# Attention-weight transpose moved from the Tensor engine to 32×32 Vector-engine transposes, with the score layout regrouped by token pair

A Trainium2 kernel in raw Bass, reviewed for correctness before it was run.

## The reference

~~~python
import numpy as np
import jax
import jax.numpy as jnp
def _softmax(x, axis=-1):
    return jax.nn.softmax(x, axis=axis)
def _gelu(x):
    return jax.nn.gelu(x, approximate=True)
def _silu(x):
    return jax.nn.silu(x)
def _sigmoid(x):
    return jax.nn.sigmoid(x)
def _layernorm(x, axis=-1, eps=1e-05):
    m = jnp.mean(x, axis=axis, keepdims=True)
    v = jnp.var(x, axis=axis, keepdims=True)
    return (x - m) / jnp.sqrt(v + eps)
def _scatter_add(tgt, idx, src, axis=0):
    return tgt.at[idx].add(src)
def _segment_sum(src, seg, n):
    return jax.ops.segment_sum(src, seg, n)
kernel_name = 'mk_adj_resnorm_d1_adj_r2_e5d22d'
def setup_inputs(seed: int=0):
    np.random.seed(seed)
    _w = jnp.asarray
    def _rec_inputs():
        import jax
        import jax.numpy as jnp
        _gk = jax.random.key(seed)
        x = 0.0002141 + 1 * jax.random.normal(jax.random.fold_in(_gk, 1), (128, 64, 384), jnp.float32)
        _a = jax.random.bernoulli(jax.random.fold_in(_gk, 2), 0.125, (128, 64, 64))
        _a = jnp.logical_or(_a, jnp.swapaxes(_a, -1, -2))
        _a = jnp.logical_or(_a, jnp.eye(64, dtype=bool))
        adj = _a.astype(jnp.int32)
        return (x, adj)
    x, adj = _rec_inputs()
    def _L0_gnn_setup():
        import jax, jax.numpy as jnp
        import numpy as np
        B, S, HID, DEP, DS, NTYPES = (8, 128, 384, 64, 384, 45)
        NEG = -1000000000.0
        key = jax.random.key(seed)
        ks = jax.random.split(key, 10)
        sc = lambda fan_in: 1.0 / np.sqrt(fan_in)
        return {'h': jax.random.normal(ks[0], (B, S, HID), dtype=jnp.float32), 'dep_type_matrix': jax.random.randint(ks[1], (B, S, S), 0, NTYPES), 'dep_emb_table': jax.random.normal(ks[2], (NTYPES, DEP), dtype=jnp.float32), 'W1_w': jax.random.normal(ks[3], (HID + DEP, DS), dtype=jnp.float32) * sc(HID + DEP), 'W1_b': jnp.zeros((DS,), dtype=jnp.float32), 'W2_w': jax.random.normal(ks[4], (HID + DEP, DS), dtype=jnp.float32) * sc(HID + DEP), 'W2_b': jnp.zeros((DS,), dtype=jnp.float32), 'gcn_w': jax.random.normal(ks[5], (HID, HID), dtype=jnp.float32) * sc(HID), 'gcn_b': jnp.zeros((HID,), dtype=jnp.float32), 'Wo_w': jax.random.normal(ks[6], (DS, HID), dtype=jnp.float32) * sc(DS), 'Wo_b': jnp.zeros((HID,), dtype=jnp.float32)}
    _L0_gnn_all = _L0_gnn_setup()
    _L0_gnn_in = {k: v for k, v in _L0_gnn_all.items() if k in ('dep_emb_table', 'W1_w', 'W1_b', 'W2_w', 'W2_b', 'gcn_w', 'gcn_b', 'Wo_w', 'Wo_b')}
    del _L0_gnn_all
    return {'x': x, 'adj': adj, 'L0_gnn_dep_emb_table': _L0_gnn_in['dep_emb_table'], 'L0_gnn_W1_w': _L0_gnn_in['W1_w'], 'L0_gnn_W1_b': _L0_gnn_in['W1_b'], 'L0_gnn_W2_w': _L0_gnn_in['W2_w'], 'L0_gnn_W2_b': _L0_gnn_in['W2_b'], 'L0_gnn_gcn_w': _L0_gnn_in['gcn_w'], 'L0_gnn_gcn_b': _L0_gnn_in['gcn_b'], 'L0_gnn_Wo_w': _L0_gnn_in['Wo_w'], 'L0_gnn_Wo_b': _L0_gnn_in['Wo_b']}
def reference(x, adj, L0_gnn_dep_emb_table, L0_gnn_W1_w, L0_gnn_W1_b, L0_gnn_W2_w, L0_gnn_W2_b, L0_gnn_gcn_w, L0_gnn_gcn_b, L0_gnn_Wo_w, L0_gnn_Wo_b):
    import jax
    import jax.numpy as jnp
    def _L0_gnn_ref(h, dep_type_matrix, dep_emb_table, W1_w, W1_b, W2_w, W2_b, gcn_w, gcn_b, Wo_w, Wo_b):
        import jax, jax.numpy as jnp
        import numpy as np
        B, S, HID, DEP, DS, NTYPES = (8, 128, 384, 64, 384, 45)
        NEG = -1000000000.0
        adj = dep_type_matrix != 0
        dep_emb = dep_emb_table[dep_type_matrix]
        hi_t = jnp.einsum('bid,de->bie', h, W1_w[:HID])[:, :, None, :] + jnp.einsum('bijd,de->bije', dep_emb, W1_w[HID:]) + W1_b
        hj_t = jnp.einsum('bjd,de->bje', h, W2_w[:HID])[:, None, :, :] + jnp.einsum('bijd,de->bije', dep_emb, W2_w[HID:]) + W2_b
        relevance = jnp.sum(hi_t * hj_t, axis=-1)
        masked = jnp.where(adj, relevance, NEG)
        A = jax.nn.softmax(masked, axis=2)
        h_syn = h
        for _ in range(1):
            aggregated = jnp.einsum('bij,bjd->bid', A, h_syn)
            h_syn = jax.nn.relu(aggregated @ gcn_w + gcn_b)
        return h_syn @ Wo_w + Wo_b
    x = _layernorm(x + _L0_gnn_ref(x, adj, L0_gnn_dep_emb_table, L0_gnn_W1_w, L0_gnn_W1_b, L0_gnn_W2_w, L0_gnn_W2_b, L0_gnn_gcn_w, L0_gnn_gcn_b, L0_gnn_Wo_w, L0_gnn_Wo_b), axis=-1)
    return x
_drawn_inputs = setup_inputs
def setup_inputs(seed=0):
    import zlib
    import numpy as np
    out = dict(_drawn_inputs(seed))
    spreads = {'L0_gnn_W1_b': (0.0, 0.1),
     'L0_gnn_W2_b': (0.0, 0.1),
     'L0_gnn_gcn_b': (0.0, 0.1),
     'L0_gnn_Wo_b': (0.0, 0.1)}
    factors = {}
    for name, (base, spread) in spreads.items():
        noise = np.random.default_rng([zlib.crc32(name.encode()), seed]).standard_normal(out[name].shape)
        drawn = base * np.exp(spread * noise) if base else spread * noise
        out[name] = jnp.asarray(drawn.astype(out[name].dtype))
    for name, factor in factors.items():
        out[name] = (out[name] * factor).astype(out[name].dtype)
    return out
~~~

## The kernel before

This version passed the check below.

Parts that the change does not touch are left out, as marked.

~~~python
from contextlib import ExitStack
import concourse.bass as bass
from concourse import mybir
F32 = mybir.dt.float32
F32R = mybir.dt.float32r
I32 = mybir.dt.int32
ALU = mybir.AluOpType
ACT = mybir.ActivationFunctionType
AX_X = mybir.AxisListType.X
AX_XY = mybir.AxisListType.XY
P = 128
NEG = 1.0e9
EPS = 1e-5
WARM_UP = 384, 384, 192
def gnn_layernorm_kernel(nc, x, x_t, adj, adj_t, edge, biases, w1_t, w2_t, gcn_w, wo_w, wo_b, out):
    HID, TOKENS = x_t.shape
    NODES = adj.shape[2]
    EDIM, NTYPES = edge.shape[0], edge.shape[1] - 2 * HID
    C = HID // P
    PAIRS = 4
    GT = PAIRS * P
    GROUPS = TOKENS // GT
    HALVES = PAIRS // 2
    MIX = PAIRS * NODES
    LAST = GROUPS - 1
    assert 2 * NODES == P and GROUPS % 2 == 0 and GROUPS >= 4
    x_rows = x.rearrange("b n d -> (b n) d").rearrange("(g q p) d -> g p q d", q=PAIRS, p=P)
    out_rows = out.rearrange("b n d -> (b n) d").rearrange("(g q p) d -> g p q d", q=PAIRS, p=P)
    xt_cols = x_t.rearrange("(c p) (g t) -> g p c t", p=P, t=GT)
    adj_rows = adj.rearrange("(g e n) i j -> g e i n j", e=2, n=PAIRS)
    x_pair = x.rearrange("b n d -> (b n) d").rearrange("(m p) d -> m p d", p=P)
    out_pair = out.rearrange("b n d -> (b n) d").rearrange("(m p) d -> m p d", p=P)
    xt_pair = x_t.rearrange("(c p) (m t) -> m p c t", p=P, t=P)
    adj_pair = adj.rearrange("b i j -> (b i) j").rearrange("(m p) j -> m p j", p=P)
    adjt_pair = adj_t.rearrange("b j i -> (b j) i").rearrange("(m p) i -> m p i", p=P)
    with ExitStack() as ctx:
        def sb(name, shape, dt=F32):
            return ctx.enter_context(nc.sbuf_tensor(name, shape, dt))
        def sem(name):
            return ctx.enter_context(nc.semaphore(name))
        xt_hi = sb("xt_hi", [P, 2, C, GT], F32R)
        xt_lo = sb("xt_lo", [P, 2, C, GT], F32R)
        wo_hi = sb("wo_hi", [P, C, HID], F32R)
        wo_lo = sb("wo_lo", [P, C, HID], F32R)
        z_hi = sb("z_hi", [P, C, GT], F32R)
# ... lines 46 to 52 left out
        gcn_lo = sb("gcn_lo", [P, C, HID], F32R)
        ident = sb("ident", [P, P])
        w1t_sb = sb("w1t_sb", [P, C, HID])
        w2t_sb = sb("w2t_sb", [P, C, HID + 1])
# ... lines 57 to 119 left out
        banks = ctx.enter_context(nc.psum_tensor("banks", [P, 8, 512], F32))
        bank = [banks[:, i, :] for i in range(8)]
        score = bank[0]
        GEMM_BANK = [bank[2], bank[3], bank[1]]
        PROJ_BANK = bank[4:7]
        PROJ1_BANK = bank[1:4]
        M_BANK = bank[4:7]
        U_BANK = bank[7]
        C_BANK = bank[3]
        C_WIDTH = 32
        WARM_BANK = bank[3]
        MIX_BANK = ((4, 4, 6), (5, 5, 7))
        BLOCKS = 0, 2, 1
        K_AT = C * NODES
# ... lines 134 to 179 left out
        wo_lo_ready = sem("wo_lo_ready")
        xhi = sem("xhi")
        xlo = sem("xlo")
        negm = sem("negm")
        xb = sem("xb")
        proj_mm = sem("proj_mm")
        gt_ready = sem("gt_ready")
        score_mm = sem("score_mm")
        gemm_mm = sem("gemm_mm")
        mix_part = sem("mix_part")
        xu_ready = sem("xu_ready")
        srow_ready = sem("srow_ready")
        masked = sem("masked")
        expd = sem("expd")
        normed = sem("normed")
        turn_mm = sem("turn_mm")
        at_ready = sem("at_ready")
        mix_begun = sem("mix_begun")
        mix_mm = sem("mix_mm")
        zhi = sem("zhi")
        zlo = sem("zlo")
        hshi = sem("hshi")
        less_ready = sem("less_ready")
        hslo = sem("hslo")
        out_mm = sem("out_mm")
        added = sem("added")
        statd = sem("statd")
        aggrd = sem("aggrd")
        veps_ready = sem("veps_ready")
        rstd_ready = sem("rstd_ready")
        y_ready = sem("y_ready")
# ... lines 211 to 284 left out
        STORES = [HALVES * (GROUPS // 2), HALVES * (GROUPS // 2 - 1) + PAIRS]
        block = ctx.enter_context(nc.Block())
        @block.sync
        def _(sp):
            def load_adj(g, slot):
                for e in range(2):
                    sp.dma_start(adj_sb[e * NODES:(e + 1) * NODES, slot], adj_rows[g][e]).then_inc(adj_loaded[slot], 16)
            sp.dma_start(w2t_sb[:, 0, 0:HID], w2_t[0:P]).then_inc(w12_loaded[0], 16)
            sp.dma_start(w2e_sb, edge[:, NTYPES + HID:]).then_inc(edge_loaded[1], 16)
            for slot in range(2):
                sp.sem_inc(stored[slot], 1)
            for c in range(1, C):
                sp.dma_start(w2t_sb[:, c, 0:HID], w2_t[c * P:(c + 1) * P]).then_inc(w12_loaded[c], 16)
            sp.dma_start(xt_sb[:, 0, :, 0:GT // 2], xt_cols[0][:, :, 0:GT // 2]).then_inc(xt0_loaded, 16)
            sp.dma_start(xt_sb[:, 0, :, GT // 2:GT], xt_cols[0][:, :, GT // 2:GT]).then_inc(xt_loaded[0], 16)
            sp.dma_start(xt_sb[:, 1], xt_cols[1]).then_inc(xt_loaded[1], 16)
            sp.dma_start(x_sb[:, 0], x_rows[0]).then_inc(x_loaded[0], 16)
            load_adj(0, 0)
# ... lines 303 to 309 left out
            def body(g, par):
# ... lines 311 to 313 left out
                if before(g, GROUPS - 2):
                    sp.wait_ge(score_mm, g + 1)
                    sp.wait_ge(xlo, g + 1)
                    sp.dma_start(xt_sb[:, par], xt_cols[g + 2]).then_inc(xt_loaded[par], 16)
                    sp.wait_ge(masked, 3 * (g + 1))
                    sp.wait_ge(adjmax, g + 1)
# ... lines 320 to 334 left out
                for h in range(HALVES):
                    sp.wait_ge(y_ready, HALVES * (g - 2) + h + 1)
                    sp.dma_start(out_rows[g - 2][:, 2 * h:2 * h + 2], y_sb[:, par, 2 * h:2 * h + 2]).then_inc(stored[par], 16)
                sp.wait_ge(stored[par], 1 + 16 * HALVES * half(g, par))
                sp.dma_start(y_sb[:, par], x_rows[g]).then_inc(y_loaded[par], 16)
            run(sp, body)
            for q in range(PAIRS - 1):
                if q < HALVES:
                    sp.wait_ge(y_end, q + 5)
                else:
                    sp.wait_ge(y_ready, HALVES * (LAST - 2) + q - 1)
                sp.dma_start(out_rows[LAST][:, q], y_home(LAST, 1)[:, q]).then_inc(stored[1], 16)
            again = is_general(sp)
            for slot in range(2):
                sp.wait_ge(stored[slot], 1 + 16 * STORES[slot])
            with sp.If(again):
                sp.sem_inc(pair_stored, 1)
                with sp.Fori(0, TOKENS // P) as n:
                    sp.wait_ge(pair_stored, 1 + 16 * n)
                    sp.dma_start(xt_sb[:, 0, :, 0:P], xt_pair[n]).then_inc(pair_xt_loaded, 16)
                    sp.dma_start(x_sb[:, 0, 0, :], x_pair[n]).then_inc(pair_x_loaded, 16)
                    sp.dma_start(adj_sb[:, 0, 0, :], adj_pair[n]).then_inc(pair_adj_loaded, 16)
# ... lines 357 to 361 left out
        def _(pe):
            def three(acc, a_hi, a_lo, b_hi, b_lo, first, last):
                pe.matmul(acc, a_hi, b_hi, start=first, stop=False)
                pe.matmul(acc, a_hi, b_lo, start=False, stop=False)
                return pe.matmul(acc, a_lo, b_hi, start=False, stop=last)
            def proj(g, par, into=PROJ_BANK, parts=range(C * C)):
                for part in parts:
                    f, c = part // C, part % C
                    fs = slice(f * P, (f + 1) * P)
                    mm = three(into[f][:, 0:GT], m_hi[:, c, fs], m_lo[:, c, fs],
                               xt_hi[:, par, c, :], xt_lo[:, par, c, :], c == 0, c == C - 1)
                    if c == C - 1:
                        mm.then_inc(proj_mm, 1)
            def score_stage(g, par):
                pe.wait_ge(gt_ready, C * (g + 1))
                for n in range(PAIRS):
                    for c in range(C):
                        for e in range(2):
                            q, h = HALVES * e + n // 2, n % 2
                            ts = slice(q * P + h * NODES, q * P + (h + 1) * NODES)
                            mm = pe.matmul(score[e * NODES:(e + 1) * NODES, n * NODES:(n + 1) * NODES],
                                           gt_sb[:, c, ts], xt_sb[:, par, c, ts], start=(c == 0), stop=(c == C - 1))
                mm.then_inc(score_mm, 1)
            def gemm(g):
                for f in range(C):
                    fs = slice(f * P, (f + 1) * P)
                    if static(g, LAST):
                        pe.wait_ge(added, PAIRS * (g - 1))
                    elif not (static(g, 0) or static(g, LAST - 1) and f == C - 1):
                        pe.wait_ge(added, PAIRS * (g - 1) + f + 2)
                    for n, c in enumerate(BLOCKS):
                        if f == 0:
                            pe.wait_ge(zlo, C * g + n + 1)
                        mm = three(gemm_bank(g)[f][:, 0:GT], gcn_hi[:, c, fs], gcn_lo[:, c, fs],
                                   z_hi[:, c, :], z_lo[:, c, :], n == 0, n == C - 1)
                    mm.then_inc(gemm_mm, 1)
            def turned(q):
                at = q % HALVES * P + q // HALVES * NODES
                return slice(at, at + NODES)
            def turn(g):
                pe.wait_ge(normed, 2 * (g + 1))
                for v in range(HALVES):
                    mm = pe.transpose(score[:, v * P:(v + 1) * P],
                                      weights[:, 2 * v:2 * v + 2, :].rearrange("p h n -> p (h n)"), ident[:])
                mm.then_inc(turn_mm, 1)
            def mix(g, par):
                pe.wait_ge(at_ready, g + 1)
                if static(g, 0):
                    pe.wait_ge(gt_ready, C)
                elif not static(g, LAST):
                    pe.wait_ge(gt_ready, C * (g + 2))
                pe.sem_inc(mix_begun, 1)
                def pass_of(*streams):
                    for q in range(PAIRS):
                        for f, h in streams:
                            at = MIX * (f % 2)
                            rows = slice(h * NODES, (h + 1) * NODES)
                            for e in range(2):
                                mm = pe.matmul(
                                    bank[MIX_BANK[h][f]][e * NODES:(e + 1) * NODES, at + q * NODES:at + (q + 1) * NODES],
                                    x_sb[rows, par, q, f * P + e * NODES:f * P + (e + 1) * NODES],
                                    at_sb[rows, turned(q)], start=True, stop=True)
                    return mm
                pass_of((0, 1), (0, 0))
                pass_of((1, 1), (1, 0)).then_inc(mix_part, 1)
                pass_of((2, 1), (2, 0)).then_inc(mix_mm, 1)
            def out(g, q):
                if q < HALVES or static(g, LAST):
                    pe.wait_ge(hslo, C * (g + 1))
                if static(g, LAST) and q < HALVES:
                    pe.wait_ge(added, PAIRS * (g - 1) + q + 1)
                elif q == PAIRS - 1 and static(g, LAST - 2):
                    pe.wait_ge(hslo, C * (g + 1) + 1)
                elif q == PAIRS - 1 and before(g, LAST - 2):
                    pe.wait_ge(added, PAIRS * g + 1)
                ts = slice(q * P, (q + 1) * P)
                high, low = hs_home(g)
                for n, c in enumerate(BLOCKS):
                    mm = three(out_bank(g, q)[:, 0:HID], high[:, c, ts], low[:, c, ts], wo_hi[:, c, :], wo_lo[:, c, :],
                               n == 0, n == C - 1)
                mm.then_inc(out_mm, 1)
            def warm(n):
                pe.matmul(WARM_BANK[:, 0:n], zero[:].to_broadcast([P, P]), zero[:].to_broadcast([P, n]),
                          start=True, stop=True)
            pe.wait_ge(warm_zero, 1)
            for n in WARM_UP:
                warm(n)
            def m_stage(c):
                pe.wait_ge(w12_loaded[c], 32)
                for d in range(C):
                    mm = pe.matmul(M_BANK[d][:, 0:HID + 1], w1t_sb[:, c, d * P:(d + 1) * P], w2t_sb[:, c, :],
                                   start=(c == 0), stop=(c == C - 1))
                    if c == C - 1:
                        mm.then_inc(m_mm, 1)
            def r_stage(d):
                for c in range(C):
# ... lines 458 to 468 left out
            for c in range(C):
                mm = pe.matmul(C_BANK[:, 2 * c * C_WIDTH:2 * (c + 1) * C_WIDTH], edge_sb[:, NTYPES + c * P:NTYPES + (c + 1) * P],
                               pair, start=True, stop=True)
            mm.then_inc(c_mm, 1)
            pe.wait_ge(c2_ready, 2)
            for d in range(C):
                for e in range(2):
                    at = d * P + e * NODES
                    pe.matmul(M_BANK[d][e * NODES:(e + 1) * NODES, HID:HID + 1], w1t_sb[:, 0, at:at + NODES],
                              c2_sb[:, 0:1], start=False, stop=False)
            m_stage(1)
# ... lines 480 to 484 left out
            pe.wait_ge(ones_ready, 1)
            pe.matmul(score[:, K_AT:K_AT + C], ones[:].to_broadcast([P, P]), c12_sb[:],
                      start=True, stop=True).then_inc(rk_mm, 1)
            pe.wait_ge(m_lo_ready, C)
            pe.wait_ge(u_sb_ready, 1)
            pe.wait_ge(xt0_lo, C)
            pe.wait_ge(xlo, 1)
            proj(0, 0, PROJ_BANK, range(C))
            pe.wait_ge(u_diag_ready, 1)
            pe.matmul(U_BANK[:, 0:HID], ones[:].to_broadcast([P, P]), u_diag, start=True, stop=True).then_inc(u_mm, 1)
            proj(0, 0, PROJ_BANK, range(C, C * C))
            pe.wait_ge(xlo, 2)
            proj(1, 1, PROJ1_BANK, range(2))
            def body(g, par):
                if not static(g, 0):
                    mix(g - 1, 1 - par)
                score_stage(g, par)
                if static(g, 0):
                    proj(1, 1, PROJ1_BANK, range(2, C * C - 1))
                    pe.wait_ge(ident_ready, 1)
                    turn(g)
                    proj(1, 1, PROJ1_BANK, range(C * C - 1, C * C))
                    return
                if static(g, 1):
                    pe.wait_ge(gcn_lo_ready, 1)
                gemm(g - 1)
                turn(g)
                if static(g, LAST):
                    out(g - 2, 3)
                    mix(g, par)
                    out(g - 1, 0)
                    out(g - 1, 1)
                    gemm(g)
                    out(g - 1, 2)
                    out(g - 1, 3)
                    for q in range(PAIRS):
                        out(g, q)
                    return
                pe.wait_ge(xlo, g + 2)
                proj(g + 1, 1 - par)
                if static(g, 1):
                    pe.wait_ge(wo_lo_ready, 1)
# ... lines 527 to 529 left out
            pe.wait_ge(rowmax_ready, 1)
            pe.wait_ge(at_ready, GROUPS)
            pe.transpose(score[0:1, 0:P], row_max[:], ident[:]).then_inc(rowmax_mm, 1)
            with pe.If(is_general(pe)):
                for slot in range(2):
                    pe.wait_ge(stored[slot], 1 + 16 * STORES[slot])
                for n, w, emb in ((0, w1e_sb, emb1_sb), (1, w2e_sb, emb2_sb)):
                    for c in range(C):
                        mm = pe.matmul(bank[1 + n][:, c * NTYPES:(c + 1) * NTYPES], w[:, c * P:(c + 1) * P], emb,
                                       start=True, stop=True)
                mm.then_inc(c_all_mm, 1)
                pe.wait_ge(c_all_ready, 1)
                pe.wait_ge(c12_ready, 1)
# ... lines 543 to 547 left out
                for c in range(C):
                    mm = pe.matmul(bank[5][:, 0:NTYPES], ones[:].to_broadcast([P, P]), c12_all[:, c, :],
                                   start=(c == 0), stop=(c == C - 1))
                mm.then_inc(tables_mm, 1)
                pe.wait_ge(tables_ready, 1)
                with pe.Fori(0, TOKENS // P) as n:
# ... lines 554 to 560 left out
                    for acc, table in ((bank[2][:, 0:HID], gcn_sb), (bank[3][:, 0:NTYPES], u_all),
                                       (bank[4][:, 0:NTYPES], r_all)):
                        for c in range(C):
                            mm = pe.matmul(acc, xt_sb[:, 0, c, 0:P], table[:, c, :],
                                           start=(c == 0), stop=(c == C - 1))
                    mm.then_inc(pair_x_mm, 1)
                    pe.wait_ge(pair_x_ready, n + 1)
                    for c in range(C):
                        pe.matmul(score[:, 0:P], gt_sb[:, c, 0:P], xt_sb[:, 0, c, 0:P], start=(c == 0), stop=False)
                    pe.wait_ge(pair_pick, 6 * n + 3)
                    pe.matmul(score[:, 0:P], pick_r[:], ident[:], start=False, stop=True).then_inc(pair_score_mm, 1)
                    pe.wait_ge(pair_attn, n + 1)
                    pe.transpose(score[:, P:2 * P], attn[:, 0, :], ident[:]).then_inc(pair_turn_mm, 1)
                    pe.wait_ge(pair_at_ready, n + 1)
                    for f in range(C):
                        mm = pe.matmul(bank[5][:, f * P:(f + 1) * P], x_sb[:, 1, 0, f * P:(f + 1) * P],
                                       at_sb[:, 0:P], start=True, stop=True)
                    mm.then_inc(pair_mix_mm, 1)
                    pe.wait_ge(pair_hs_ready, n + 1)
                    for c in range(C):
                        mm = pe.matmul(bank[6][:, 0:HID], hs_sb[:, c, 0:P], wo_sb[:, c, :],
                                       start=(c == 0), stop=(c == C - 1))
                    mm.then_inc(pair_out_mm, 1)
        @block.scalar
        def _(act):
            act.dma_start(w1t_sb[:, 0], w1_t[0:P]).then_inc(w12_loaded[0], 16)
            act.dma_start(edge_sb[0:EDIM], edge[:, 0:NTYPES + HID]).then_inc(edge_loaded[0], 16)
            act.dma_start(bias_sb[:], biases).then_inc(bias_loaded, 16)
            for c in range(1, C):
                act.dma_start(w1t_sb[:, c], w1_t[c * P:(c + 1) * P]).then_inc(w12_loaded[c], 16)
            def split_x(g, slot):
                act.wait_ge(xt_loaded[slot], 16 * (half(g, slot) + 1))
                act.copy(xt_hi[:, slot], xt_sb[:, slot]).then_inc(xhi, 1)
            def project_out(g, of=PROJ_BANK, parts=range(C)):
                for f in parts:
                    act.wait_ge(proj_mm, C * g + f + 1)
                    act.activation(gt_sb[:, f, :], of[f][:, 0:GT], ACT.Identity,
                                   bias=r_sb[:, f:f + 1]).then_inc(gt_ready, 1)
            def row_terms(g):
                act.wait_ge(xu_ready, g + 1)
                for e in range(2):
                    for h in range(2):
                        at, of = slice(e * NODES, (e + 1) * NODES), slice(h * NODES, (h + 1) * NODES)
                        a = act.activation(srow[at, h:PAIRS:2], xu_row[of, HALVES * e:HALVES * (e + 1)], ACT.Identity,
                                           bias=k_sb[of, 0:1])
                a.then_inc(srow_ready, 1)
            def normalise_last(g, slot, n, pairs):
                act.wait_ge(nmr_ready, n)
                for q in pairs:
                    at = column(g, q)
                    a = act.activation(y_home(g, slot)[:, q, :], y_home(g, slot)[:, q, :], ACT.Identity,
                                       bias=nmr[:, at:at + 1], scale=rstd[:, at:at + 1])
                a.then_inc(y_end, 1)
            act.wait_ge(xt0_loaded, 16)
            for c in range(C):
                act.copy(xt_hi[:, 0, c, 0:GT // 2], xt_sb[:, 0, c, 0:GT // 2]).then_inc(xt0_hi, 1)
            act.wait_ge(xt_loaded[0], 16)
            act.copy(xt_hi[:, 0, :, GT // 2:GT], xt_sb[:, 0, :, GT // 2:GT]).then_inc(xhi, 1)
            for d in range(C):
                act.wait_ge(m_mm, d + 1)
                act.copy(m_hi[:, d, :], M_BANK[d][:, 0:HID]).then_inc(m_hi_ready, 1)
            split_x(1, 1)
            act.wait_ge(gcn_loaded, 16)
            act.copy(gcn_hi[:], gcn_sb[:]).then_inc(gcn_hi_ready, 1)
            act.wait_ge(rk_ready, 2)
            project_out(0)
            act.wait_ge(wo_loaded, 16)
            act.copy(wo_hi[:], wo_sb[:]).then_inc(wo_hi_ready, 1)
            row_terms(0)
            def weigh(g):
                act.wait_ge(masked, 3 * (g + 1))
                for q in range(PAIRS):
                    a = act.activation(prob[:, q, :], rel[:, q, :], ACT.Exp, bias=nmax[:, q:q + 1],
                                       accum_out=psum_row[:, q:q + 1])
                a.then_inc(expd, 1)
            def split_z(g):
                act.wait_ge(mix_part, g + 1)
                for n, f in enumerate(BLOCKS):
                    if n == 1:
                        act.wait_ge(mix_mm, g + 1)
                    elif n == C - 1:
                        act.wait_ge(zlo, C * g + 1)
                    act.copy(by_graph(z_hi[:, f, :]), mixed(f)).then_inc(zhi, 1)
            def hidden(g):
                if static(g, 0):
                    act.wait_ge(ngb_ready, 1)
                else:
                    act.wait_ge(hslo, C * g)
                for f in range(C):
                    act.wait_ge(gemm_mm, C * g + f + 1)
                    act.activation(hs_home(g)[0][:, f, :], gemm_bank(g)[f][:, 0:GT], ACT.Relu,
                                   bias=gb_sb[:, f:f + 1]).then_inc(hshi, 1)
                    act.wait_ge(hshi, C * g + f + 1)
                    act.activation(less_sb[:, f, :], f32(hs_home(g)[0][:, f, :]), ACT.Identity,
                                   bias=ngb_sb[:, f:f + 1]).then_inc(less_ready, 1)
            def body(g, par):
                if static(g, 0):
                    project_out(1, PROJ1_BANK, range(1))
                    weigh(g)
                    project_out(1, PROJ1_BANK, range(1, 2))
                    act.wait_ge(xt_loaded[par], 32)
                    act.copy(xt_hi[:, par, 0], xt_sb[:, par, 0])
                    act.wait_ge(turn_mm, 1)
                    act.copy(at_sb[:], score[:, 0:MIX]).then_inc(at_ready, 1)
                    act.copy(xt_hi[:, par, 1], xt_sb[:, par, 1])
                    project_out(1, PROJ1_BANK, range(2, C))
                    act.copy(xt_hi[:, par, 2], xt_sb[:, par, 2]).then_inc(xhi, 1)
                    return
                split_z(g - 1)
                if static(g, 1):
                    row_terms(g)
                weigh(g)
                hidden(g - 1)
                act.wait_ge(turn_mm, g + 1)
                act.copy(at_sb[:], score[:, 0:MIX]).then_inc(at_ready, 1)
                if before(g, LAST - 1):
                    split_x(g + 2, par)
                if before(g, LAST):
                    project_out(g + 1)
                    row_terms(g + 1)
                else:
                    split_z(g)
                    normalise_last(LAST - 2, 1, 1, (0, 1))
                    normalise_last(LAST - 2, 1, 1, (2, 3))
                    hidden(g)
            run(act, body)
            normalise_last(LAST - 1, 0, 2, (0, 1))
            normalise_last(LAST - 1, 0, 3, (2, 3))
            for q in range(HALVES):
                normalise_last(LAST, 1, q + 4, (q,))
            act.wait_ge(y_ready, HALVES * (LAST - 1))
            act.dma_start(out_rows[LAST][:, PAIRS - 1], y_home(LAST, 1)[:, PAIRS - 1]).then_inc(stored[1], 16)
            with act.If(is_general(act)):
                with act.Fori(0, TOKENS // P) as n:
                    act.wait_ge(pair_rel, 5 * (n + 1))
                    act.activation(prob[:, 0, :], rel[:, 0, :], ACT.Exp, bias=nmax[:, 0:1],
                                   accum_out=psum_row[:, 0:1]).then_inc(pair_exp, 1)
                    act.wait_ge(pair_turn_mm, n + 1)
                    act.copy(at_sb[:, 0:P], score[:, P:2 * P]).then_inc(pair_at_ready, 1)
                    act.wait_ge(pair_mix_mm, n + 1)
                    for f in range(C):
                        a = act.activation(hs_sb[:, f, 0:P], bank[5][:, f * P:(f + 1) * P], ACT.Relu,
                                           bias=gb_sb[:, f:f + 1])
                    a.then_inc(pair_hs_ready, 1)
        @block.vector
        def _(dve):
            def row_products(g, slot):
                dve.wait_ge(x_loaded[slot], 16 * (half(g, slot) + 1))
                if not static(g, 0):
                    dve.wait_ge(srow_ready, g)
                for q in range(PAIRS):
                    a = dve.scalar_tensor_tensor(products[:, q, :], x_sb[:, slot, q, :], 1.0, u_row[:], ALU.mult, ALU.mult,
# ... lines 713 to 758 left out
            for c in range(C):
                dve.wait_ge(xt0_hi, c + 1)
                dve.tensor_tensor(xt_lo[:, 0, c, 0:GT // 2], xt_sb[:, 0, c, 0:GT // 2],
                                  f32(xt_hi[:, 0, c, 0:GT // 2]), ALU.subtract).then_inc(xt0_lo, 1)
            for d in range(C):
                dve.wait_ge(m_hi_ready, d + 1)
                dve.tensor_tensor(m_lo[:, d, :], M_BANK[d][:, 0:HID], f32(m_hi[:, d, :]),
                                  ALU.subtract).then_inc(m_lo_ready, 1)
            dve.tensor_copy(u_sb[:], banks[:, 4:7, HID]).then_inc(u_sb_ready, 1)
            dve.wait_ge(ident_ready, 1)
            dve.wait_ge(u_sb_ready, 1)
            for d in range(C):
                a = dve.tensor_scalar(u_diag[:, d * P:(d + 1) * P], ident[:], u_sb[:, d:d + 1], None, ALU.mult)
            a.then_inc(u_diag_ready, 1)
            dve.wait_ge(rk_mm, 1)
            dve.tensor_copy(r_sb[:], score[:, 0:K_AT:NODES]).then_inc(rk_ready, 1)
            dve.tensor_reduce(k_sb[:], score[:, K_AT:K_AT + C], AX_X, ALU.add).then_inc(rk_ready, 1)
            dve.wait_ge(u_mm, 1)
            dve.tensor_copy(u_row[:], U_BANK[:, 0:HID]).then_inc(u_ready, 1)
            dve.wait_ge(u_ready, 1)
            row_products(0, 0)
            dve.wait_ge(gcn_hi_ready, 1)
            dve.tensor_tensor(gcn_lo[:], gcn_sb[:], f32(gcn_hi[:]), ALU.subtract).then_inc(gcn_lo_ready, 1)
            def most(slot):
                dve.tensor_tensor(adj_max[:], adj_max[:], adj_sb[:, slot], ALU.max).then_inc(adjmax, 1)
            def low_z(g):
                for n, f in enumerate(BLOCKS):
                    dve.wait_ge(zhi, C * g + n + 1)
                    for h in range(HALVES):
                        a = dve.tensor_tensor(by_graph(z_lo[:, f, :])[:, h], mixed(f)[:, h],
                                              by_graph(f32(z_hi[:, f, :]))[:, h], ALU.subtract)
                    a.then_inc(zlo, 1)
            def low_hidden(g, f):
                dve.wait_ge(less_ready, C * g + f + 1)
                dve.scalar_tensor_tensor(hs_home(g)[1][:, f, :], gemm_bank(g)[f][:, 0:GT], ngb_sb[:, f:f + 1],
                                         less_sb[:, f, :], ALU.max, ALU.subtract).then_inc(hslo, 1)
            def body(g, par):
                if not static(g, 0):
                    low_z(g - 1)
                dve.wait_ge(score_mm, g + 1)
                dve.wait_ge(negm, g + 1)
                dve.wait_ge(srow_ready, g + 1)
                for q in range(PAIRS):
                    a = dve.scalar_tensor_tensor(rel[:, q, :], score[:, q * NODES:(q + 1) * NODES],
                                                 srow[:, q:q + 1], adj_sb[:, par, q, :], ALU.add, ALU.mult)
                a.then_inc(masked, 1)
                dve.wait_ge(masked, 3 * g + 1)
                dve.tensor_tensor(rel[:], rel[:], neg_sb[:, par], ALU.add).then_inc(masked, 1)
                dve.wait_ge(masked, 3 * g + 2)
                dve.tensor_reduce(nmax[:], rel[:], AX_X, ALU.max, negate=True).then_inc(masked, 1)
                if not (static(g, 0) or static(g, 1) or static(g, LAST)):
                    dve.wait_ge(statd, PAIRS * (g - 1))
                if static(g, 0):
                    dve.wait_ge(max_zero, 1)
                else:
                    dve.wait_ge(adjmax, g)
                most(par)
                if not (static(g, 0) or static(g, 1) or static(g, LAST)):
                    moments(g - 2, range(PAIRS))
                dve.wait_ge(expd, g + 1)
                dve.reciprocal(rsum[:], psum_row[:]).then_inc(normed, 1)
                dve.wait_ge(normed, 2 * g + 1)
                dve.tensor_tensor(weights[:], prob[:], rsum[:].rearrange("p (q o) -> p q o", o=1)
                                  .to_broadcast([P, PAIRS, NODES]), ALU.mult).then_inc(normed, 1)
                if static(g, LAST):
                    dve.wait_ge(adjmax, GROUPS)
                    dve.tensor_reduce(row_max[:], adj_max[:], AX_XY, ALU.max).then_inc(rowmax_ready, 1)
                if before(g, LAST):
                    row_products(g + 1, 1 - par)
                if not (static(g, 0) or static(g, 1) or static(g, LAST)):
                    for h in range(HALVES):
                        normalise(g - 2, par, g - 1, (2 * h, 2 * h + 1))
                if not static(g, 0):
                    for f in range(C):
                        low_hidden(g - 1, f)
                if before(g, LAST):
                    if not static(g, 0):
                        for q in range(PAIRS - 1 if static(g, LAST - 1) else PAIRS):
                            residual(g - 1, 1 - par, q)
                    return
# ... lines 839 to 858 left out
            dve.wait_ge(rowmax_mm, 1)
            dve.tensor_reduce(all_max[:], score[0:1, 0:P], AX_X, ALU.max).then_inc(allmax_ready, 1)
            dve.wait_ge(allmax_ready, 1)
            dve.tensor_scalar(general[:], all_max[:], 1.0, None, ALU.is_gt).then_inc(general_ready, 1)
            normalise(LAST, 1, LAST + 5, (PAIRS - 1,))
            with dve.If(is_general(dve)):
# ... lines 865 to 884 left out
                with dve.Fori(0, TOKENS // P) as n:
# ... lines 886 to 922 left out
                    dve.wait_ge(pair_rel, 5 * n + 4)
                    dve.tensor_reduce(nmax[:, 0:1], rel[:, 0, :], AX_X, ALU.max, negate=True).then_inc(pair_rel, 1)
                    dve.wait_ge(pair_exp, n + 1)
                    dve.reciprocal(rsum[:, 0:1], psum_row[:, 0:1]).then_inc(pair_rsum, 1)
# ... lines 927 to 947 left out
        def _(pool):
            def split_x(g, slot):
                pool.wait_ge(xhi, g + 1)
                pool.tensor_tensor(xt_lo[:, slot], xt_sb[:, slot], f32(xt_hi[:, slot]),
                                   ALU.subtract).then_inc(xlo, 1)
# ... lines 953 to 976 left out
            pool.iota(kinds[:], pattern=[[1, NTYPES]], base=0, channel_multiplier=0).then_inc(kinds_ready, 1)
            pool.memset(ident[:], 0.0).then_inc(ident_zero, 1)
            pool.wait_ge(ident_zero, 1)
            pool.affine_select(out=ident[:], in_=ident[:], compare_op=ALU.not_equal, fill=1.0, base=0,
                               pattern=[[-1, P]], channel_multiplier=1).then_inc(ident_ready, 1)
            pool.wait_ge(xhi, 1)
            pool.tensor_tensor(xt_lo[:, 0, :, GT // 2:GT], xt_sb[:, 0, :, GT // 2:GT],
                               f32(xt_hi[:, 0, :, GT // 2:GT]), ALU.subtract).then_inc(xlo, 1)
            split_x(1, 1)
            pool.wait_ge(adj_loaded[0], 32)
            mask(0, 0)
            pool.wait_ge(wob_loaded, 16)
            def body(g, par):
                if not (static(g, 0) or static(g, 1) or static(g, LAST)):
                    inverse_std(g - 1, g - 2, slice(0, PAIRS))
                pool.wait_ge(normed, 2 * (g + 1))
                if before(g, LAST):
                    pool.wait_ge(adj_loaded[1 - par], 32 * (half(g + 1, 1 - par) + 1))
# ... lines 995 to 998 left out
                elif not (static(g, 0) or static(g, LAST)):
                    pool.wait_ge(y_ready, HALVES * (g - 1))
                if not static(g, 0):
                    bias_x(g - 1, 1 - par)
# ... lines 1003 to 1024 left out
def kernel(x, adj, L0_gnn_dep_emb_table, L0_gnn_W1_w, L0_gnn_W1_b, L0_gnn_W2_w, L0_gnn_W2_b,
# ... lines 1026 to 1049 left out
    for name, a in laid_out.items():
        a = np.ascontiguousarray(a)
        arrays[f"in_{name}_dram"] = a
        args.append(nc.dram_tensor(f"in_{name}_dram", a.shape, mybir.dt.from_np(a.dtype), kind="ExternalInput").ap())
    out = nc.dram_tensor("out_0_dram", x.shape, F32, kind="ExternalOutput").ap()
# ... lines 1055 to 1058 left out
~~~

## The change

The change takes the per-group transpose of the attention weights off the Tensor engine and removes the PSUM round trip and the Scalar copy that followed. Scores are regrouped so that column block `n`, partition half `e` holds graph `2n+e`, which is the layout `x_sb` already has, so `srow` becomes one activation over all partitions. The Vector engine then builds `at_sb` directly from `weights`: one blockwise transpose of the whole tile, then four transposes that put the off-diagonal 32×32 squares in place. With the Scalar engine no longer pausing for the transpose, the split of group 2's `x_t` moves into body 1.

~~~diff
--- before.py
+++ after.py
@@ -8,8 +8,9 @@
 ACT = mybir.ActivationFunctionType
 AX_X = mybir.AxisListType.X
 AX_XY = mybir.AxisListType.XY
 P = 128
+SQUARE = 32
 NEG = 1.0e9
 EPS = 1e-5
 WARM_UP = 384, 384, 192
 def gnn_layernorm_kernel(nc, x, x_t, adj, adj_t, edge, biases, w1_t, w2_t, gcn_w, wo_w, wo_b, out):
@@ -26,9 +27,9 @@
     assert 2 * NODES == P and GROUPS % 2 == 0 and GROUPS >= 4
     x_rows = x.rearrange("b n d -> (b n) d").rearrange("(g q p) d -> g p q d", q=PAIRS, p=P)
     out_rows = out.rearrange("b n d -> (b n) d").rearrange("(g q p) d -> g p q d", q=PAIRS, p=P)
     xt_cols = x_t.rearrange("(c p) (g t) -> g p c t", p=P, t=GT)
-    adj_rows = adj.rearrange("(g e n) i j -> g e i n j", e=2, n=PAIRS)
+    adj_rows = adj.rearrange("(g n e) i j -> g e i n j", e=2, n=PAIRS)
     x_pair = x.rearrange("b n d -> (b n) d").rearrange("(m p) d -> m p d", p=P)
     out_pair = out.rearrange("b n d -> (b n) d").rearrange("(m p) d -> m p d", p=P)
     xt_pair = x_t.rearrange("(c p) (m t) -> m p c t", p=P, t=P)
     adj_pair = adj.rearrange("b i j -> (b i) j").rearrange("(m p) j -> m p j", p=P)
@@ -191,9 +192,8 @@
         srow_ready = sem("srow_ready")
         masked = sem("masked")
         expd = sem("expd")
         normed = sem("normed")
-        turn_mm = sem("turn_mm")
         at_ready = sem("at_ready")
         mix_begun = sem("mix_begun")
         mix_mm = sem("mix_mm")
         zhi = sem("zhi")
@@ -376,10 +376,9 @@
                 pe.wait_ge(gt_ready, C * (g + 1))
                 for n in range(PAIRS):
                     for c in range(C):
                         for e in range(2):
-                            q, h = HALVES * e + n // 2, n % 2
-                            ts = slice(q * P + h * NODES, q * P + (h + 1) * NODES)
+                            ts = slice(n * P + e * NODES, n * P + (e + 1) * NODES)
                             mm = pe.matmul(score[e * NODES:(e + 1) * NODES, n * NODES:(n + 1) * NODES],
                                            gt_sb[:, c, ts], xt_sb[:, par, c, ts], start=(c == 0), stop=(c == C - 1))
                 mm.then_inc(score_mm, 1)
             def gemm(g):
@@ -394,17 +393,8 @@
                             pe.wait_ge(zlo, C * g + n + 1)
                         mm = three(gemm_bank(g)[f][:, 0:GT], gcn_hi[:, c, fs], gcn_lo[:, c, fs],
                                    z_hi[:, c, :], z_lo[:, c, :], n == 0, n == C - 1)
                     mm.then_inc(gemm_mm, 1)
-            def turned(q):
-                at = q % HALVES * P + q // HALVES * NODES
-                return slice(at, at + NODES)
-            def turn(g):
-                pe.wait_ge(normed, 2 * (g + 1))
-                for v in range(HALVES):
-                    mm = pe.transpose(score[:, v * P:(v + 1) * P],
-                                      weights[:, 2 * v:2 * v + 2, :].rearrange("p h n -> p (h n)"), ident[:])
-                mm.then_inc(turn_mm, 1)
             def mix(g, par):
                 pe.wait_ge(at_ready, g + 1)
                 if static(g, 0):
                     pe.wait_ge(gt_ready, C)
@@ -419,9 +409,9 @@
                             for e in range(2):
                                 mm = pe.matmul(
                                     bank[MIX_BANK[h][f]][e * NODES:(e + 1) * NODES, at + q * NODES:at + (q + 1) * NODES],
                                     x_sb[rows, par, q, f * P + e * NODES:f * P + (e + 1) * NODES],
-                                    at_sb[rows, turned(q)], start=True, stop=True)
+                                    at_sb[rows, q * NODES:(q + 1) * NODES], start=True, stop=True)
                     return mm
                 pass_of((0, 1), (0, 0))
                 pass_of((1, 1), (1, 0)).then_inc(mix_part, 1)
                 pass_of((2, 1), (2, 0)).then_inc(mix_mm, 1)
@@ -499,17 +489,13 @@
                 if not static(g, 0):
                     mix(g - 1, 1 - par)
                 score_stage(g, par)
                 if static(g, 0):
-                    proj(1, 1, PROJ1_BANK, range(2, C * C - 1))
-                    pe.wait_ge(ident_ready, 1)
-                    turn(g)
-                    proj(1, 1, PROJ1_BANK, range(C * C - 1, C * C))
+                    proj(1, 1, PROJ1_BANK, range(2, C * C))
                     return
                 if static(g, 1):
                     pe.wait_ge(gcn_lo_ready, 1)
                 gemm(g - 1)
-                turn(g)
                 if static(g, LAST):
                     out(g - 2, 3)
                     mix(g, par)
                     out(g - 1, 0)
@@ -597,14 +583,9 @@
                     act.activation(gt_sb[:, f, :], of[f][:, 0:GT], ACT.Identity,
                                    bias=r_sb[:, f:f + 1]).then_inc(gt_ready, 1)
             def row_terms(g):
                 act.wait_ge(xu_ready, g + 1)
-                for e in range(2):
-                    for h in range(2):
-                        at, of = slice(e * NODES, (e + 1) * NODES), slice(h * NODES, (h + 1) * NODES)
-                        a = act.activation(srow[at, h:PAIRS:2], xu_row[of, HALVES * e:HALVES * (e + 1)], ACT.Identity,
-                                           bias=k_sb[of, 0:1])
-                a.then_inc(srow_ready, 1)
+                act.activation(srow[:], xu_row[:], ACT.Identity, bias=k_sb[:, 0:1]).then_inc(srow_ready, 1)
             def normalise_last(g, slot, n, pairs):
                 act.wait_ge(nmr_ready, n)
                 for q in pairs:
                     at = column(g, q)
@@ -656,24 +637,16 @@
             def body(g, par):
                 if static(g, 0):
                     project_out(1, PROJ1_BANK, range(1))
                     weigh(g)
-                    project_out(1, PROJ1_BANK, range(1, 2))
-                    act.wait_ge(xt_loaded[par], 32)
-                    act.copy(xt_hi[:, par, 0], xt_sb[:, par, 0])
-                    act.wait_ge(turn_mm, 1)
-                    act.copy(at_sb[:], score[:, 0:MIX]).then_inc(at_ready, 1)
-                    act.copy(xt_hi[:, par, 1], xt_sb[:, par, 1])
-                    project_out(1, PROJ1_BANK, range(2, C))
-                    act.copy(xt_hi[:, par, 2], xt_sb[:, par, 2]).then_inc(xhi, 1)
+                    project_out(1, PROJ1_BANK, range(1, C))
                     return
                 split_z(g - 1)
                 if static(g, 1):
                     row_terms(g)
+                    split_x(g + 1, 1 - par)
                 weigh(g)
                 hidden(g - 1)
-                act.wait_ge(turn_mm, g + 1)
-                act.copy(at_sb[:], score[:, 0:MIX]).then_inc(at_ready, 1)
                 if before(g, LAST - 1):
                     split_x(g + 2, par)
                 if before(g, LAST):
                     project_out(g + 1)
@@ -791,8 +764,17 @@
             def low_hidden(g, f):
                 dve.wait_ge(less_ready, C * g + f + 1)
                 dve.scalar_tensor_tensor(hs_home(g)[1][:, f, :], gemm_bank(g)[f][:, 0:GT], ngb_sb[:, f:f + 1],
                                          less_sb[:, f, :], ALU.max, ALU.subtract).then_inc(hslo, 1)
+            def turn(g):
+                dve.wait_ge(normed, 2 * (g + 1))
+                dve.transpose(at_sb[:], weights[:].rearrange("p q n -> p (q n)"))
+                crossed = at_sb[:].rearrange("p (q n) -> p q n", n=NODES)
+                for to, of in ((1, 0), (0, 1), (3, 2), (2, 3)):
+                    i, j = of % 2 * SQUARE, to % 2 * SQUARE
+                    a = dve.transpose(crossed[to * SQUARE:(to + 1) * SQUARE, :, i:i + SQUARE],
+                                      weights[of * SQUARE:(of + 1) * SQUARE, :, j:j + SQUARE])
+                a.then_inc(at_ready, 1)
             def body(g, par):
                 if not static(g, 0):
                     low_z(g - 1)
                 dve.wait_ge(score_mm, g + 1)
@@ -819,8 +801,9 @@
                 dve.reciprocal(rsum[:], psum_row[:]).then_inc(normed, 1)
                 dve.wait_ge(normed, 2 * g + 1)
                 dve.tensor_tensor(weights[:], prob[:], rsum[:].rearrange("p (q o) -> p q o", o=1)
                                   .to_broadcast([P, PAIRS, NODES]), ALU.mult).then_inc(normed, 1)
+                turn(g)
                 if static(g, LAST):
                     dve.wait_ge(adjmax, GROUPS)
                     dve.tensor_reduce(row_max[:], adj_max[:], AX_XY, ALU.max).then_inc(rowmax_ready, 1)
                 if before(g, LAST):
~~~

## The check

The check is the build for the chip, then a run in the instruction-level simulator with its race detector on. The run must end, and the outputs must be finite and agree with the reference within bounds. The ways it can end:

A. it passes
B. a data race: two accesses to the same memory (SBUF, PSUM or DRAM) that nothing orders, a PSUM bank conflict among them
C. a semaphore race: a wait that different increments can meet, or an increment or clear that is not ordered with a wait and can change what the wait sees
D. deadlock or hang: instructions wait on each other for ever, whether the build finds the cycle, the simulator stops, or the run times out
E. NaN or inf turns up in an output or on the way
F. wrong values: finite, but they differ from the reference by more than the check allows
G. a read of memory that was never written or still holds another tile's data, or an access out of bounds
H. the build refuses the kernel: no space, an operand or instruction that the hardware rules do not allow, or a check of the builder such as low-precision accumulation
I. the chip stops the program with an error

## The review, before the run

**Layout.** `adj_rows` is now `(g n e)`, so partition `e*64+i`, block `n` is graph `2n+e`. `score_stage` uses `ts = n*P + e*NODES`, the same graph. `srow[p, n]` needs token `n*128+p`, which is `xu_row[p, n]`, so the single activation with `k_sb[:, 0:1]` is right. `rel`, `neg_sb` and `adj_max` are elementwise in this layout. `mix` wants `at_sb[h*64+j, q*64+i] = A[2q+h][i,j]`, and its slice `q*NODES:(q+1)*NODES` agrees.

**Transpose indices.** The VectorE page of the Trainium skill says that this engine transposes each 32×32 block independently. The first call is therefore right for squares whose row and column parity match. For `(to, of) = (1, 0)`, `i = 0` and `j = 32`: quadrant 1, columns 0–31 of each graph receive quadrant 0, columns 32–63, transposed. The other three pairs work the same way, and all four wrong squares per graph pair are replaced. Operands are `[32, 4, 32]` on both sides, and each run of 32 is one square. No byte of `at_sb` is left unwritten.

**`weights` read after write.** `dve.wait_ge(normed, 2 * (g + 1))` covers both increments of group g.

**`at_sb`.** `mix(g)` waits `at_ready >= g+1`, and the last transpose of each group adds one, giving `GROUPS` in total for the final wait. For reuse, `turn(g+1)` follows `dve.wait_ge(score_mm, g + 2)`. `score_stage(g+1)` is issued after `mix(g)` on the in-order Tensor engine, so the reads are over.

**`score` bank.** `score_stage(g+1)` follows `mix(g)`, which waits for the Vector engine to pass its score read. The final `row_max` transpose waits `at_ready >= GROUPS`.

**Orderings that `turn_mm` used to carry.**
- `at_ready` no longer implies that `hidden(g-1)` finished. Middle trips of `mix` still wait `gt_ready >= C*(g+2)`, which comes after it in Scalar order. `mix(LAST)` writes banks 4–7, away from `GEMM_BANK`.
- `prob` and `psum_row` are rewritten only after `masked` of the next group, which follows the Vector reads.
- `proj(g+1)` may start earlier, but `gemm(g-1)` has already waited for every `zlo` of banks 4–7.
- `xt_hi[:, par]` is rewritten after `weigh(g)`, hence after `score_mm` and `proj(g)`.
- `ident`: the Tensor engine no longer waits `ident_ready`, but it waits `u_diag_ready`, which the Vector engine raises after its own `ident_ready` wait.

**`xhi` and deadlock.** Increments stay in order: 1, 2, then `split_x(2, 0)` and `split_x(3, 1)` in body 1. The third waits `xt_loaded[0] >= 32`, loaded by SP after `score_mm >= 1` and `xlo >= 1`. It now sits behind `split_z(0)` and `row_terms(1)`. Those need `mix(0)`, the first `low_z(0)` step and `row_products(1, 1)`, none of which needs `xlo = 3`. GpSimd may block on `xhi >= 3`, but the mask for group 1 appears to come first in its body, so `negm` is raised. The Tensor wait `xlo >= 3` comes after `gemm(0)`. No cycle was found.

**Body 0.** `proj(1, 1, …, range(2, C * C))` gives `proj_mm` 4, 5, 6. `project_out(1)` cannot overwrite `gt_sb` before `score_stage(0)` is done.

**Least trusted place.** In `turn`, `dve.transpose(at_sb[:], …)` writes the off-diagonal squares, and four later Vector instructions write them again with no wait between. A detector that treats any same-engine overlap as unordered would report it. The code elsewhere adds same-engine waits for read after write. `warm(n)` already overwrites one region repeatedly without a wait, although on the Tensor engine. By the VectorE page's hold rule, the first correction is held because its output starts in another quadrant, so the chip would land the writes in order. No read lies between the two writes.

A smaller doubt is whether the builder takes 3-D operands and a quadrant shift in a Vector transpose. The ISA's multi-dimensional patterns favour it.

Chances: A 0.67, B 0.15, C 0.01, D 0.03, E 0.01, F 0.05, G 0.01, H 0.06, I 0.01.

Forecast: A

## The result

The version failed with a data race.

~~~text
RaceCondition: Single-core race (core 0)
WRITE(at_sb) without proper synchronization with prior op WRITE(at_sb) which is DVE instruction #42, but this WRITE is only synchronized with DVE instructions through #41.
Prior Instruction I-1971 : DVE StreamTranspose wait:S[normed]>=2 out=[dt.float32@at_sb_set:[[256, 128], [1, 256]]] in=[dt.float32@weights_set:[[256, 128], [1, 256]]] 
Current Instruction I-1972 : DVE StreamTranspose out=[dt.float32@at_sb_set+8192:[[256, 32], [64, 4], [1, 32]]] in=[dt.float32@weights_set+32:[[256, 32], [64, 4], [1, 32]]] 
~~~

## The repair

A later version passed the same check. Against the failing version:

~~~diff
--- before.py
+++ after.py
@@ -187,18 +187,19 @@
         gt_ready = sem("gt_ready")
         score_mm = sem("score_mm")
         gemm_mm = sem("gemm_mm")
         mix_part = sem("mix_part")
         xu_ready = sem("xu_ready")
         srow_ready = sem("srow_ready")
         masked = sem("masked")
         expd = sem("expd")
         normed = sem("normed")
+        turned = sem("turned")
         at_ready = sem("at_ready")
         mix_begun = sem("mix_begun")
         mix_mm = sem("mix_mm")
         zhi = sem("zhi")
         zlo = sem("zlo")
         hshi = sem("hshi")
         less_ready = sem("less_ready")
         hslo = sem("hslo")
         out_mm = sem("out_mm")
@@ -761,19 +762,20 @@
                         a = dve.tensor_tensor(by_graph(z_lo[:, f, :])[:, h], mixed(f)[:, h],
                                               by_graph(f32(z_hi[:, f, :]))[:, h], ALU.subtract)
                     a.then_inc(zlo, 1)
             def low_hidden(g, f):
                 dve.wait_ge(less_ready, C * g + f + 1)
                 dve.scalar_tensor_tensor(hs_home(g)[1][:, f, :], gemm_bank(g)[f][:, 0:GT], ngb_sb[:, f:f + 1],
                                          less_sb[:, f, :], ALU.max, ALU.subtract).then_inc(hslo, 1)
             def turn(g):
                 dve.wait_ge(normed, 2 * (g + 1))
-                dve.transpose(at_sb[:], weights[:].rearrange("p q n -> p (q n)"))
+                dve.transpose(at_sb[:], weights[:].rearrange("p q n -> p (q n)")).then_inc(turned, 1)
+                dve.wait_ge(turned, g + 1)
                 crossed = at_sb[:].rearrange("p (q n) -> p q n", n=NODES)
                 for to, of in ((1, 0), (0, 1), (3, 2), (2, 3)):
                     i, j = of % 2 * SQUARE, to % 2 * SQUARE
                     a = dve.transpose(crossed[to * SQUARE:(to + 1) * SQUARE, :, i:i + SQUARE],
                                       weights[of * SQUARE:(of + 1) * SQUARE, :, j:j + SQUARE])
                 a.then_inc(at_ready, 1)
             def body(g, par):
                 if not static(g, 0):
                     low_z(g - 1)
~~~

## Which parts matter

Each of these was run through the same check:

- only the part of the repair at lines 196 to 196 (from `at_ready = sem("at_ready")`) of the failing version: failed with a data race, as before

## Why

**The fault.** The first Vector transpose in `turn(g)` and the four after it write the same bytes of `at_sb`, and no semaphore stands between them:

- `dve.transpose(at_sb[:], weights[:].rearrange("p q n -> p (q n)"))` writes the whole tile, 128 partitions by 256 columns. It has no `.then_inc`.
- The loop over `((1, 0), (0, 1), (3, 2), (2, 3))` then overwrites the off-diagonal 32×32 squares through `crossed`. No wait stands between it and the whole-tile transpose.

**How the message arises.**

1. The prior instruction carries `wait:S[normed]>=2`. `turn` waits for `2 * (g + 1)`, so this is group 0.
2. The prior output pattern `[[256, 128], [1, 256]]` is all of `at_sb`.
3. The current instruction writes `at_sb_set+8192` with `[[256, 32], [64, 4], [1, 32]]`. A row is 256 elements, so 8192 is partition 32, column 0. That is `to = 1`, `i = 0`.
4. Its input is `weights_set+32`, which is partition 0, column 32, so `of = 0`, `j = 32`. This is the first correction, pair `(1, 0)`.
5. The wait on `normed` covers the earlier reciprocal and multiply. By program order the multiply that raises `normed` to 2 should be #41, though the message does not name it.
6. The whole-tile transpose is #42 and raises nothing. The first correction can therefore only be known to follow #41.

The detector does not take program order on the Vector engine as order between two overlapping writes.

**The repair.** Three lines act together:

- `turned = sem("turned")` declares a semaphore.
- `.then_inc(turned, 1)` on the whole-tile transpose signals its completion.
- `dve.wait_ge(turned, g + 1)` holds the corrections until that completion. There is one increment per group, so the count after group g's transpose is `g + 1`.

This is a real order between the writes, not only a silenced check, because the increment belongs to the first write itself. The run with only the declaration failed with a data race as before, so the declaration does nothing until it is raised and waited on. The increment and the wait were not run apart. By the code, the wait could not be met without the increment, and the increment would order nothing without the wait.

**What needed no change.** The single increment of `at_ready` on the last correction passed the check as it stood. The four corrections write disjoint squares, so they do not overwrite one another: partitions 32–63 and 96–127 at columns 0–31 of each graph, and partitions 0–31 and 64–95 at columns 32–63. The regrouped scores, the single `srow` activation, the moved `split_x` and the removal of `turn_mm` all stand unchanged in the version that passed.

**Not settled.** The passing kernel has `warm(n)`, which rewrites the same PSUM columns on the Tensor engine without a wait and is not reported. The evidence does not show why the two cases are judged differently.

## On a chip

Probably only the checker objects. By the hold model on the Trainium skill's VectorE page, an instruction whose output starts in another quadrant than the last SBUF output waits for every earlier Vector instruction to finish, and the first correction moves from quadrant 0 to quadrant 1. That page calls this a model no vendor document describes, and nothing shown ran on a chip; if the writes did land out of order, wrong squares would stay in `at_sb` and the attention weights would be wrong.

## The review in hindsight

The review named the exact place and mechanism: four later Vector instructions write the squares "again with no wait between", and "A detector that treats any same-engine overlap as unordered would report it". It still gave B only 0.15 and chose A.

Three steps, none shown false in itself, were given too much weight against the doubt. "By the VectorE page's hold rule" argues about the chip, while the check is the simulator's race detector. "`warm(n)` already overwrites one region repeatedly without a wait" takes a precedent that the review itself marks as the Tensor engine's and still lets it count for the Vector engine. "No read lies between the two writes" assumes that only a read makes an overlap matter.

The lines printed pointed the other way. `rel` is rewritten in place only after `dve.wait_ge(masked, 3 * g + 1)`, and `adj_max`, after group 0, only after `dve.wait_ge(adjmax, g)`. Both are read-after-write as well, so they do not isolate the case. They do show two Vector rewrites that wait on their predecessor's semaphore on the same engine. The whole-tile transpose, with no `.then_inc` at all, raised nothing that the corrections could wait on.

The rest of the review held up: the layout, the semaphore counts, the lost `turn_mm` orderings and the builder's acceptance of the 3-D transposes all agree with the version that passed.

## What to carry to other kernels

When one Vector instruction fills a tile and later ones patch parts of it, treat the overlap as a write-after-write hazard that needs a semaphore wait or an explicit drain, even on one engine. If a semaphore is used, check that its increment, on the first write or on a later Vector compute instruction ahead of the patch, signals the first write's completion and that the patch waits for it; a declaration alone changes nothing, as the partial run showed. Do not use the chip's likely issue behaviour, or an unreported overlap on another engine, as evidence of what the race detector accepts.
